# GRU recurrence: hidden-state transpose moved to the vector engine, recurrent weights re-laid out, reset-gate input and candidate bias preloaded into PSUM by matmul

A Trainium2 kernel in raw Bass, reviewed for correctness before it was run.

## The reference

~~~python
import numpy as np
import jax
import jax.numpy as jnp
def _softmax(x, axis=-1):
    return jax.nn.softmax(x, axis=axis)
def _gelu(x):
    return jax.nn.gelu(x, approximate=True)
def _silu(x):
    return jax.nn.silu(x)
def _sigmoid(x):
    return jax.nn.sigmoid(x)
def _layernorm(x, axis=-1, eps=1e-05):
    m = jnp.mean(x, axis=axis, keepdims=True)
    v = jnp.var(x, axis=axis, keepdims=True)
    return (x - m) / jnp.sqrt(v + eps)
def _scatter_add(tgt, idx, src, axis=0):
    return tgt.at[idx].add(src)
def _segment_sum(src, seg, n):
    return jax.ops.segment_sum(src, seg, n)
kernel_name = 'mk_cond_resid_d2_seqx_r4_64bf8c'
def setup_inputs(seed: int=0):
    np.random.seed(seed)
    _w = jnp.asarray
    def _rec_inputs():
        import jax
        import jax.numpy as jnp
        _rk = jax.random.key(seed)
        x = -0.0003929 + 0.9999 * jax.random.normal(jax.random.fold_in(_rk, 1), (16, 256, 512), jnp.float32)
        _lenS = 256 - jax.random.randint(jax.random.fold_in(_rk, 7), (16,), 0, max(1, 256 // 4) + 1, jnp.int32)
        _lenS2 = 256 - jax.random.randint(jax.random.fold_in(_rk, 8), (16,), 0, max(1, 256 // 4) + 1, jnp.int32)
        cond_2048 = 0.00782532 + 1.00527 * jax.random.normal(jax.random.fold_in(_rk, 11), (16, 512), jnp.float32)
        return (x, cond_2048)
    x, cond_2048 = _rec_inputs()
    def _L0_cond_setup():
        import jax, jax.numpy as jnp
        import numpy as np
        HEADS = 16
        EPS = 1e-06
        def _rms_norm(x, g):
            xf = x.astype(jnp.float32)
            y = xf * jax.lax.rsqrt(jnp.mean(xf * xf, axis=-1, keepdims=True) + EPS)
            return y.astype(x.dtype) * g
        key = jax.random.key(seed)
        ks = jax.random.split(key, 6)
        b, n, dim, emb_dim = (4, 512, 512, 512)
        d_head = dim // HEADS
        return {'x': jax.random.normal(ks[0], (b, n, dim), jnp.float32), 'emb': jax.random.normal(ks[1], (b, 1, emb_dim), jnp.float32), 'W_emb': jax.random.normal(ks[2], (emb_dim, 2 * dim), jnp.float32) * emb_dim ** (-0.5), 'b_emb': jnp.zeros((2 * dim,), jnp.float32), 'g_norm': jnp.ones((dim,), jnp.float32), 'W_qkv': jax.random.normal(ks[3], (dim, 3 * dim), jnp.float32) * dim ** (-0.5), 'g_q': jnp.ones((d_head,), jnp.float32), 'g_k': jnp.ones((d_head,), jnp.float32), 'W_out': jax.random.normal(ks[4], (dim, dim), jnp.float32) * dim ** (-0.5)}
    _L0_cond_all = _L0_cond_setup()
    _L0_cond_in = {k: v for k, v in _L0_cond_all.items() if k in ('W_emb', 'b_emb', 'g_norm', 'W_qkv', 'g_q', 'g_k', 'W_out')}
    del _L0_cond_all
    def _L1_cond_setup():
        import jax, jax.numpy as jnp
        import numpy as np
        B, T, D = (16, 128, 512)
        key = jax.random.key(seed)
        k0, k1, k2, k3 = jax.random.split(key, 4)
        scale = 1.0 / np.sqrt(D)
        return {'initial_state': jax.random.normal(k0, (B, D), jnp.float32), 'inputs': jax.random.normal(k1, (B, T, D), jnp.float32), 'W_ih': jax.random.normal(k2, (D, 3 * D), jnp.float32) * scale, 'W_hh': jax.random.normal(k3, (D, 3 * D), jnp.float32) * scale, 'b_ih': jnp.zeros((3 * D,), jnp.float32), 'b_hh': jnp.zeros((3 * D,), jnp.float32)}
    _L1_cond_all = _L1_cond_setup()
    _L1_cond_in = {k: v for k, v in _L1_cond_all.items() if k in ('W_ih', 'W_hh', 'b_ih', 'b_hh')}
    del _L1_cond_all
    return {'x': x, 'cond_2048': cond_2048, 'L0_cond_W_emb': _L0_cond_in['W_emb'], 'L0_cond_b_emb': _L0_cond_in['b_emb'], 'L0_cond_g_norm': _L0_cond_in['g_norm'], 'L0_cond_W_qkv': _L0_cond_in['W_qkv'], 'L0_cond_g_q': _L0_cond_in['g_q'], 'L0_cond_g_k': _L0_cond_in['g_k'], 'L0_cond_W_out': _L0_cond_in['W_out'], 'L1_cond_W_ih': _L1_cond_in['W_ih'], 'L1_cond_W_hh': _L1_cond_in['W_hh'], 'L1_cond_b_ih': _L1_cond_in['b_ih'], 'L1_cond_b_hh': _L1_cond_in['b_hh']}
def reference(x, cond_2048, L0_cond_W_emb, L0_cond_b_emb, L0_cond_g_norm, L0_cond_W_qkv, L0_cond_g_q, L0_cond_g_k, L0_cond_W_out, L1_cond_W_ih, L1_cond_W_hh, L1_cond_b_ih, L1_cond_b_hh):
    import jax
    import jax.numpy as jnp
    def _L0_cond_ref(x, emb, W_emb, b_emb, g_norm, W_qkv, g_q, g_k, W_out):
        import jax, jax.numpy as jnp
        import numpy as np
        HEADS = 16
        EPS = 1e-06
        def _rms_norm(x, g):
            xf = x.astype(jnp.float32)
            y = xf * jax.lax.rsqrt(jnp.mean(xf * xf, axis=-1, keepdims=True) + EPS)
            return y.astype(x.dtype) * g
        b, n, dim = x.shape
        h = HEADS
        d = dim // h
        scale_shift = emb @ W_emb + b_emb
        scale, shift = jnp.split(scale_shift, 2, axis=-1)
        xn = _rms_norm(x, g_norm) * (1.0 + scale) + shift
        qkv = xn @ W_qkv
        qkv = qkv.reshape(b, n, 3, h, d)
        q, k, v = jnp.moveaxis(qkv, 2, 0)
        q = jnp.swapaxes(q, 1, 2)
        k = jnp.swapaxes(k, 1, 2)
        v = jnp.swapaxes(v, 1, 2)
        q = _rms_norm(q, g_q)
        k = _rms_norm(k, g_k)
        logits = jnp.einsum('bhqd,bhkd->bhqk', q, k) * d ** (-0.5)
        attn = jax.nn.softmax(logits, axis=-1)
        o = jnp.einsum('bhqk,bhkd->bhqd', attn, v)
        o = jnp.swapaxes(o, 1, 2).reshape(b, n, dim)
        return o + o @ W_out
    def _L1_cond_ref(initial_state, inputs, W_ih, W_hh, b_ih, b_hh):
        import jax, jax.numpy as jnp
        import numpy as np
        B, T, D = (16, 128, 512)
        def cell(h, x):
            gi = x @ W_ih + b_ih
            gh = h @ W_hh + b_hh
            i_r, i_z, i_n = jnp.split(gi, 3, axis=-1)
            h_r, h_z, h_n = jnp.split(gh, 3, axis=-1)
            r = jax.nn.sigmoid(i_r + h_r)
            z = jax.nn.sigmoid(i_z + h_z)
            n = jnp.tanh(i_n + r * h_n)
            h_new = (1.0 - z) * n + z * h
            return (h_new, h_new)
        xs = jnp.swapaxes(inputs, 0, 1)
        _, hs = jax.lax.scan(cell, initial_state, xs)
        return jnp.swapaxes(hs, 0, 1)
    x = x + _L0_cond_ref(x, cond_2048[:, None, :], L0_cond_W_emb, L0_cond_b_emb, L0_cond_g_norm, L0_cond_W_qkv, L0_cond_g_q, L0_cond_g_k, L0_cond_W_out)
    x = x + _L1_cond_ref(cond_2048, x, L1_cond_W_ih, L1_cond_W_hh, L1_cond_b_ih, L1_cond_b_hh)
    return x
_drawn_inputs = setup_inputs
def setup_inputs(seed=0):
    import zlib
    import numpy as np
    out = dict(_drawn_inputs(seed))
    spreads = {'L0_cond_b_emb': (0.0, 0.1),
     'L0_cond_g_norm': (1.0, 0.2),
     'L0_cond_g_q': (1.0, 0.6),
     'L0_cond_g_k': (1.0, 0.6),
     'L1_cond_b_ih': (0.0, 0.311),
     'L1_cond_b_hh': (0.0, 0.499)}
    factors = {}
    for name, (base, spread) in spreads.items():
        noise = np.random.default_rng([zlib.crc32(name.encode()), seed]).standard_normal(out[name].shape)
        drawn = base * np.exp(spread * noise) if base else spread * noise
        out[name] = jnp.asarray(drawn.astype(out[name].dtype))
    for name, factor in factors.items():
        out[name] = (out[name] * factor).astype(out[name].dtype)
    return out
~~~

## The kernel before

This version passed the check below.

~~~python
from contextlib import ExitStack
import concourse.bass as bass
from concourse import mybir
F32 = mybir.dt.float32
ALU = mybir.AluOpType
ACT = mybir.ActivationFunctionType
AXX = mybir.AxisListType.X
NB = 16
T = 256
D = 512
NH = 16
DH = 32
KC = 4
ST = 8
NT = T // ST
EPS = 1e-6
class Sem:
    def __init__(self, handle):
        self.h = handle
        self.n = 0
    def up(self, k):
        self.n += k
        return (self, self.n)
class Queues:
    def __init__(self):
        self.q = {}
    def put(self, engine, fn, waits, sem, k):
        tok = sem.up(k) if sem is not None else None
        self.q.setdefault(engine, []).append((list(waits), fn, sem, k))
        return tok
    def emit(self, engine, eng):
        reached = {}
        for waits, fn, sem, k in self.q.get(engine, []):
            for tok in waits:
                if tok is None:
                    continue
                s, v = tok
                if reached.get(id(s), 0) < v:
                    eng.wait_ge(s.h, v)
                    reached[id(s)] = v
            ins = fn(eng)
            if sem is not None:
                ins.then_inc(sem.h, k)
def cond_resid_kernel(nc, x, cond, W_emb, b_emb, g_norm, W_qkv, g_q, g_k, W_out, W_ih, W_hh, b_ih, b_hh, out):
    scr = nc.dram_tensor("scr", [NT, 128, 4 * D], F32, kind="Internal").ap()
    with ExitStack() as ctx:
        def sb(name, shape):
            return ctx.enter_context(nc.sbuf_tensor(name, shape, F32))
        def sem(name):
            return Sem(ctx.enter_context(nc.semaphore(name)))
        Q = Queues()
        def pe(fn, *waits, inc=None):
            return Q.put("pe", fn, waits, inc, 1)
        def dve(fn, *waits, inc=None):
            return Q.put("dve", fn, waits, inc, 1)
        def act(fn, *waits, inc=None):
            return Q.put("act", fn, waits, inc, 1)
        before = [None]
        def pool(fn, *waits, inc):
            before[0] = Q.put("pool", fn, [before[0], *waits], inc, 1)
            return before[0]
        def dma(dst, src, *waits, inc):
            return Q.put("sp", lambda e: e.dma_start(dst, src), waits, inc, 16)
        oT = sb("oT", [128, KC, T, NB])
        wA = sb("wA", [128, KC, 3 * D])
        wout = sb("wout", [128, KC, D])
        wih = sb("wih", [128, KC, 3 * D])
        ident = sb("ident", [128, 128])
        Aff = sb("Aff", [128, KC, NB])
        Shf = sb("Shf", [128, KC, NB])
        condT = sb("condT", [128, KC, NB])
        cnat = oT[0:NB, 0, 0:32, :].rearrange("p t b -> p (t b)")
        vnat = oT[0:14, 0, 32:40, :].rearrange("p t b -> p (t b)")
        vT = sb("vT", [128, 14])
        bembc = vT[:, 0:8]
        gnc = vT[:, 8:12]
        gqk = vT[:, 12:14]
        gqs = sb("gqs", [128, 1])
        ssx = sb("ssx", [128, 2])
        msx = sb("msx", [128, 2])
        rx = sb("rx", [128, 2])
        ssq = sb("ssq", [128, 2, NH])
        msq = sb("msq", [128, 2, NH])
        rq = sb("rq", [128, 2, NH])
        mh = sb("mh", [128, NH])
        nmx = sb("nmx", [128, 2, 4])
        rsum = sb("rsum", [128, 2, 4])
        rinv = sb("rinv", [128, 2, 4])
        R = sb("R", [128, 20992])
        top = [0]
        def region(n):
            a = top[0]
            top[0] += n
            assert top[0] <= 20992
            return R[:, a:a + n]
        xb = region(1024).rearrange("p (i d) -> p i d", i=2)
        xnT = region(1024).rearrange("p (c t) -> p c t", c=KC)
        V = region(2048).rearrange("p (e i d) -> p e i d", e=2, i=2)
        raw = region(2048).rearrange("p (r d) -> p r d", r=4)
        sq = region(1024).rearrange("p (r d) -> p r d", r=2)
        qT = region(2048).rearrange("p (e c t) -> p e c t", e=2, c=KC)
        kT = region(512).rearrange("p (c t) -> p c t", c=KC)
        kbd = region(8192).rearrange("p (e c j t) -> p e c j t", e=2, c=KC, j=4)
        P = region(2048).rearrange("p (e j t) -> p e j t", e=2, j=4)
        PT = region(1024).rearrange("p (j k t) -> p j k t", j=4, k=2)
        rB = sb("rB", [128, 2, 128])
        rTs = sb("rTs", [128, 2, 128])
        wemb = kbd.rearrange("p e c j t -> p (e c j t)")[:, 0:KC * 2 * D].rearrange("p (c n) -> p c n", c=KC)
        top[0] = 0
        GI = region(8192).rearrange("p (e s g f) -> p e s g f", e=2, s=ST, g=4)
        outG = region(2048).rearrange("p (e s f) -> p e s f", e=2, s=ST)
        nat = region(4096).rearrange("p (e n) -> p e n", e=2)
        xnat = region(1024).rearrange("p (e n) -> p e n", e=2)
        x1T = region(1024).rearrange("p (e c t) -> p e c t", e=2, c=KC)
        bias = region(1536)
        bhh = outG.rearrange("p e s f -> p (e s f)")[:, 0:3 * D]
        hG = region(256).rearrange("p (e f) -> p e f", e=2)
        hT = region(128)
        bhn = region(128)
        tmp = region(128 * 9).rearrange("p (k f) -> p k f", k=9)
        v_ar, v_r, v_u, v_v, v_w, v_n, v_az, v_z, v_d = (tmp[:, k, :] for k in range(9))
        ps = ctx.enter_context(nc.psum_tensor("ps", [128, 8, 512], F32))
        pS = [ps[:, 2 * e:2 * e + 2, :].rearrange("p a (j t) -> p (a j) t", t=T) for e in range(2)]
        pP = ps[:, 4:6, :].rearrange("p a (j k t) -> p (a j) k t", j=2, k=2)
        pO = [ps[:, 6, 128 * e:128 * e + 128] for e in range(2)]
        pR = [ps[:, 6, 256 + 128 * e:384 + 128 * e] for e in range(2)]
        pM = ps[:, 7, :]
        s_lc = sem("s_lc")
        s_lwe = sem("s_lwe")
        s_lw = sem("s_lw")
        s_lwo = sem("s_lwo")
        s_lwh = sem("s_lwh")
        s_x = sem("s_x")
        s_id = sem("s_id")
        s_k0 = sem("s_k0")
        s_cT = sem("s_cT")
        s_cTs = sem("s_cTs")
        s_ss = sem("s_ss")
        s_aff = sem("s_aff")
        s_ssx = sem("s_ssx")
        s_rx = sem("s_rx")
        s_xs = sem("s_xs")
        s_xT = sem("s_xT")
        s_xn = sem("s_xn")
        s_qkv = sem("s_qkv")
        s_raw = sem("s_raw")
        s_sq = sem("s_sq")
        s_red = sem("s_red")
        s_rq = sem("s_rq")
        s_nrm = sem("s_nrm")
        s_qT = sem("s_qT")
        s_qTs = sem("s_qTs")
        s_kTs = sem("s_kTs")
        s_kbd = sem("s_kbd")
        s_v = sem("s_v")
        s_S = sem("s_S")
        s_mx = sem("s_mx")
        s_ex = sem("s_ex")
        s_ri = sem("s_ri")
        s_rb = sem("s_rb")
        s_P = sem("s_P")
        s_pa = sem("s_pa")
        s_pd = sem("s_pd")
        s_rT = sem("s_rT")
        s_pv = sem("s_pv")
        s_o = sem("s_o")
        dma(cnat, cond, inc=s_lc)
        t_we = dma(wemb, W_emb.rearrange("(c p) n -> p c n", p=128), inc=s_lwe)
        dma(vnat[0:8, :], b_emb.rearrange("(c p) -> c p", p=128), inc=s_lc)
        dma(vnat[8:12, :], g_norm.rearrange("(c p) -> c p", p=128), inc=s_lc)
        for j in range(4):
            dma(vnat[12:13, 32 * j:32 * j + 32], g_q.rearrange("(o p) -> o p", o=1), inc=s_lc)
            t_cs = dma(vnat[13:14, 32 * j:32 * j + 32], g_k.rearrange("(o p) -> o p", o=1), inc=s_lc)
        t_id0 = pool(lambda e: e.memset(ident[:, :], 0.0), inc=s_id)
        t_id = pool(lambda e: e.affine_select(out=ident[:, :], in_=ident[:, :], compare_op=ALU.not_equal, fill=1.0,
                                              base=0, pattern=[[-1, 128]], channel_multiplier=1), t_id0, inc=s_id)
        t_mh = pool(lambda e: e.memset(mh[:, :], -0.5), inc=s_id)
        xtok = {}
        def x_load(b):
            xtok["x"] = dma(xb, x[b].rearrange("(i p) d -> p i d", p=128), xtok.get("xT"), inc=s_x)
        def x_square(b):
            for i in range(2):
                r = sqn[0] % 2
                sqn[0] += 1
                xtok["ssx"] = act(lambda e, i=i, r=r: e.activation(sq[:, r, :], xb[:, i, :], ACT.Square,
                                                                   accum_out=ssx[:, i:i + 1]),
                                  xtok["x"], sqfree.get(r), xtok.get("rx"), inc=s_ssx)
                sqfree[r] = xtok["ssx"]
            t = pool(lambda e: e.tensor_scalar(msx[:, :], ssx[:, :], 1.0 / D, EPS, ALU.mult, ALU.add),
                     xtok["ssx"], xtok.get("rx"), inc=s_rx)
            xtok["rx"] = pool(lambda e: e.tensor_tensor(rx[:, :], msx[:, :], mh[:, 0:2], ALU.pow),
                              t, t_mh, xtok.get("xs"), inc=s_rx)
        def x_scale(b):
            for i in range(2):
                xtok["xs"] = dve(lambda e, i=i: e.tensor_scalar(xb[:, i, :], xb[:, i, :], rx[:, i:i + 1], None, ALU.mult),
                                 xtok["rx"], inc=s_xs)
        misc = {"free": []}
        def x_transpose(b, half):
            v = pM.rearrange("p (c t) -> p c t", c=2)
            waits = [xtok["xs"], t_id, *misc["free"]]
            for k in range(2):
                for i in range(2):
                    c = 2 * half + k
                    last = k == 1 and i == 1
                    tok = pe(lambda e, k=k, i=i, c=c: e.transpose(v[:, k, 128 * i:128 * i + 128],
                                                                  xb[:, i, 128 * c:128 * c + 128], ident[:, :]),
                             *waits, inc=s_xT if last else None)
            if half:
                xtok["xT"] = tok
            for k in range(2):
                c = 2 * half + k
                xtok["xn"] = dve(lambda e, k=k, c=c: e.tensor_scalar(xnT[:, c, :], v[:, k, :], Aff[:, c, b:b + 1],
                                                                     Shf[:, c, b:b + 1], ALU.mult, ALU.add),
                                 tok, t_aff, xtok.get("qkv"), inc=s_xn)
            misc["free"] = [xtok["xn"]]
        sqn = [0]
        sqfree = {}
        rawn = [0]
        rawfree = {}
        redfree = {}
        gtok = {}
        ready = {}
        kready = {}
        used = {}
        def project(b, i, g):
            waits = [xtok["xn"], t_w, *misc["free"]]
            for c in range(KC):
                tok = pe(lambda e, c=c: e.matmul(pM[:, :], xnT[:, c, 128 * i:128 * i + 128],
                                                 wA[:, c, g * D:(g + 1) * D], start=(c == 0), stop=(c == KC - 1)),
                         *waits, inc=s_qkv if c == KC - 1 else None)
            xtok["qkv"] = tok
            if g == 2:
                t = act(lambda e: e.copy(V[:, b % 2, i, :], pM[:, :]), tok, used.get(("pv", b - 2)), inc=s_v)
                ready.setdefault(b, []).append(t)
                misc["free"] = [t]
                return
            r = rawn[0] % 4
            rawn[0] += 1
            t1 = act(lambda e: e.copy(raw[:, r, :], pM[:, :]), tok, rawfree.get(r), inc=s_raw)
            z = sqn[0] % 2
            sqn[0] += 1
            t2 = act(lambda e: e.activation(sq[:, z, :], pM[:, :], ACT.Square), tok, sqfree.get(z), inc=s_sq)
            misc["free"] = [t1, t2]
            z2 = r % 2
            t3 = dve(lambda e: e.tensor_reduce(ssq[:, z2, :], sq[:, z, :].rearrange("p (h d) -> p h d", d=DH), AXX,
                                               ALU.add), t2, redfree.get(z2), inc=s_red)
            sqfree[z] = t3
            t4 = pool(lambda e: e.tensor_scalar(msq[:, z2, :], ssq[:, z2, :], 1.0 / DH, EPS, ALU.mult, ALU.add),
                      t3, redfree.get(z2), inc=s_rq)
            t5 = pool(lambda e: e.tensor_tensor(rq[:, z2, :], msq[:, z2, :], mh[:, :], ALU.pow), t4, t_mh,
                      redfree.get(("n", z2)), inc=s_rq)
            redfree[z2] = t5
            gtok[(b, i, g)] = (r, z2, t1, t5)
        def normalize(b, i, g):
            r, z2, t1, t5 = gtok[(b, i, g)]
            rv = raw[:, r, :].rearrange("p (h d) -> p h d", d=DH)
            t6 = dve(lambda e: e.tensor_tensor(rv, rv, rq[:, z2, :].unsqueeze(2).to_broadcast([128, NH, DH]), ALU.mult),
                     t1, t5, inc=s_nrm)
            redfree[("n", z2)] = t6
            gtok[(b, i, g)] = (r, t6)
        def turn(b, i, g):
            r, t6 = gtok.pop((b, i, g))
            v = pM.rearrange("p (c t) -> p c t", c=KC)
            waits = [t6, t_id, *misc["free"]]
            for c in range(KC):
                tok = pe(lambda e, c=c: e.transpose(v[:, c, :], raw[:, r, 128 * c:128 * c + 128], ident[:, :]),
                         *waits, inc=s_qT if c == KC - 1 else None)
            rawfree[r] = tok
            if g == 0:
                t = dve(lambda e: e.tensor_scalar(qT[:, b % 2, :, 128 * i:128 * i + 128], v, gqs[:, 0:1], None, ALU.mult),
                        tok, t_gq, used.get(("S", b - 2)), inc=s_qTs)
                ready.setdefault(b, []).append(t)
                misc["free"] = [t]
                return
            t = act(lambda e: e.copy(kT, v), tok, kready.get("kbd"), inc=s_kTs)
            misc["free"] = [t]
            for j in range(4):
                t2 = dma(kbd[32 * j:32 * j + 32, b % 2, :, j, 128 * i:128 * i + 128], kT[32 * j:32 * j + 32, :, :],
                         t, t_kz, used.get(("S", b - 2)), inc=s_kbd)
            kready["kbd"] = t2
            ready.setdefault(b, []).append(t2)
        NU = NB * 8
        at = {}
        def unit(U):
            return U // 8, (U % 8) // 2, U % 2
        def a_scores(U):
            b, c, i = unit(U)
            e2 = U % 2
            for h in range(2):
                tok = pe(lambda e, h=h: e.matmul(ps[:, 2 * e2 + h, :], qT[:, b % 2, c, 128 * i:128 * i + 128],
                                                 kbd[:, b % 2, c, 2 * h:2 * h + 2, :].rearrange("p j t -> p (j t)"),
                                                 start=True, stop=True),
                         *ready[b], at.get(("ex", U - 2)), inc=s_S if h else None)
            at[("S", U)] = tok
            if U % 8 == 7:
                used[("S", b)] = tok
            at[("mx", U)] = dve(lambda e: e.tensor_reduce(nmx[:, e2, :], pS[e2], AXX, ALU.max, negate=True),
                                tok, at.get(("ex", U - 2)), inc=s_mx)
        def a_exp(U):
            e2 = U % 2
            for j in range(4):
                tok = act(lambda e, j=j: e.activation(P[:, e2, j, :], pS[e2][:, j, :], ACT.Exp, bias=nmx[:, e2, j:j + 1],
                                                      accum_out=rsum[:, e2, j:j + 1]),
                          at[("mx", U)], at.get(("T", U - 2)), at.get(("ri", U - 2)), inc=s_ex if j == 3 else None)
            at[("ex", U)] = tok
            at[("ri", U)] = dve(lambda e: e.reciprocal(rinv[:, e2, :], rsum[:, e2, :]), tok, at.get(("rb", U - 2)), inc=s_ri)
            at[("rb", U)] = dve(lambda e: e.tensor_copy(rB[:, e2, :].rearrange("p (j d) -> p j d", j=4),
                                                         rinv[:, e2, :].unsqueeze(2).to_broadcast([128, 4, DH])),
                                 at[("ri", U)], at.get(("rT", U - 2)), inc=s_rb)
        def a_turn(U):
            e2 = U % 2
            for j in range(4):
                for k in range(2):
                    tok = pe(lambda e, j=j, k=k: e.transpose(pP[:, j, k, :], P[:, e2, j, 128 * k:128 * k + 128], ident[:, :]),
                             at[("ex", U)], at.get(("pa", U - 1)), at.get(("pd", U - 1)),
                             inc=s_P if (j, k) == (3, 1) else None)
            at[("T", U)] = tok
            at[("rT", U)] = pe(lambda e: e.transpose(pR[e2], rB[:, e2, :], ident[:, :]), at[("rb", U)], at.get(("rc", U - 1)), at.get(("o", U - 1)), inc=s_rT)
            at[("pa", U)] = act(lambda e: e.copy(PT[:, 0:2, :, :], pP[:, 0:2, :, :]), at[("T", U)], at.get(("pv", U - 1)),
                                inc=s_pa)
            at[("pd", U)] = dve(lambda e: e.tensor_copy(PT[:, 2:4, :, :], pP[:, 2:4, :, :]), at[("T", U)],
                                at.get(("pv", U - 1)), inc=s_pd)
            at[("rc", U)] = act(lambda e: e.copy(rTs[:, e2, :], pR[e2]), at[("rT", U)], at.get(("o", U - 2)), inc=s_pa)
        def a_out(U):
            b, c, i = unit(U)
            e2 = U % 2
            for k in range(2):
                for j in range(4):
                    h = 4 * c + j
                    tok = pe(lambda e, j=j, k=k, h=h: e.matmul(pO[e2][32 * j:32 * j + 32, :],
                                                               V[:, b % 2, k, 32 * h:32 * h + 32], PT[:, j, k, :],
                                                               start=(k == 0), stop=(k == 1)),
                             at[("rc", U)], at[("pd", U)], at.get(("o", U - 1)),
                             inc=s_pv if (j, k) == (3, 1) else None)
            at[("pv", U)] = tok
            if U % 8 == 7:
                used[("pv", b)] = tok
            at[("o", U)] = dve(lambda e: e.tensor_tensor(oT[:, c, 128 * i:128 * i + 128, b], pO[e2], rTs[:, e2, :], ALU.mult),
                               tok, at[("rc", U)], inc=s_o)
        x_load(0)
        t_w = dma(wA[:, :, :], W_qkv.rearrange("(c p) n -> p c n", p=128), inc=s_lw)
        for c in range(KC):
            t_cT = pe(lambda e, c=c: e.transpose(pM[:, NB * c:NB * c + NB], cnat[:, 128 * c:128 * c + 128],
                                                 ident[0:NB, 0:NB]),
                      t_cs, t_id, inc=s_cT if c == KC - 1 else None)
        t_vT = pe(lambda e: e.transpose(pM[:, 128:142], vnat, ident[0:14, 0:14]), t_cs, inc=s_cT)
        t_vTs = dve(lambda e: e.tensor_copy(vT[:, :], pM[:, 128:142]), t_vT, inc=s_cTs)
        t_cTs = dve(lambda e: e.tensor_copy(condT[:, :, :], pM[:, 0:KC * NB].rearrange("p (c b) -> p c b", c=KC)),
                    t_cT, inc=s_cTs)
        pss = ps[:, 6, 0:2 * KC * NB].rearrange("p (m b) -> p m b", b=NB)
        for m in range(2 * KC):
            for c in range(KC):
                t_ss = pe(lambda e, m=m, c=c: e.matmul(pss[:, m, :], wemb[:, c, 128 * m:128 * m + 128], condT[:, c, :],
                                                       start=(c == 0), stop=(c == KC - 1)),
                          t_cTs, t_we, inc=s_ss if (m, c) == (2 * KC - 1, KC - 1) else None)
        t_a = dve(lambda e: e.tensor_tensor(Aff[:, :, :], pss[:, 0:KC, :],
                                            vT[:, 0:KC].unsqueeze(2).to_broadcast([128, KC, NB]), ALU.add),
                  t_ss, t_vTs, inc=s_aff)
        dve(lambda e: e.tensor_tensor(Shf[:, :, :], pss[:, KC:2 * KC, :],
                                      vT[:, KC:2 * KC].unsqueeze(2).to_broadcast([128, KC, NB]), ALU.add), inc=s_aff)
        t_gq0 = dve(lambda e: e.tensor_scalar(gqs[:, :], vT[:, 12:13], float(DH) ** -0.5, None, ALU.mult), inc=s_aff)
        t_gq = dve(lambda e: e.tensor_tensor(gqs[:, :], gqs[:, :], vT[:, 13:14], ALU.mult), t_gq0, inc=s_aff)
        t_aff = dve(lambda e: e.scalar_tensor_tensor(out=Aff[:, :, :], in0=Aff[:, :, :], scalar=1.0,
                                                     in1=gnc.unsqueeze(2).to_broadcast([128, KC, NB]),
                                                     op0=ALU.add, op1=ALU.mult), t_a, inc=s_aff)
        t_kz = pool(lambda e: e.memset(kbd, 0.0), t_ss, inc=s_k0)
        misc["free"] = [t_cTs]
        x_square(0)
        x_scale(0)
        x_transpose(0, 0)
        x_transpose(0, 1)
        x_load(1)
        t_wo = dma(wout[:, :, :], W_out.rearrange("(c p) n -> p c n", p=128), inc=s_lwo)
        t_wi = dma(wih[:, :, :], W_ih.rearrange("(c p) n -> p c n", p=128), inc=s_lwo)
        x_square(1)
        project(0, 0, 1)
        project(0, 0, 0)
        normalize(0, 0, 1)
        project(0, 1, 1)
        turn(0, 0, 1)
        normalize(0, 0, 0)
        project(0, 1, 0)
        turn(0, 0, 0)
        normalize(0, 1, 1)
        project(0, 0, 2)
        turn(0, 1, 1)
        normalize(0, 1, 0)
        project(0, 1, 2)
        turn(0, 1, 0)
        x_scale(1)
        x_transpose(1, 0)
        x_transpose(1, 1)
        def slots(b):
            n, m = b + 1, b + 2
            s = {k: [] for k in range(16)}
            def place(k, f, *a):
                s[k].append(lambda: f(*a))
            if m < NB:
                place(0, x_load, m)
            if n < NB:
                order = [(0, 1), (0, 0), (1, 1), (1, 0)]
                for k, (i, g) in enumerate(order):
                    place(2 * k + 2, normalize, n, i, g)
                    place(2 * k + 3, turn, n, i, g)
                    place(2 * k, project, n, i, g)
                place(8, project, n, 0, 2)
                place(10, project, n, 1, 2)
            if m < NB:
                place(6, x_square, m)
                place(10, x_scale, m)
                place(12, x_transpose, m, 0)
                place(14, x_transpose, m, 1)
            return s
        a_scores(0)
        a_exp(0)
        for U in range(NU):
            b = U // 8
            s = slots(b)
            u = U % 8
            if U + 1 < NU:
                a_scores(U + 1)
            if U:
                a_out(U - 1)
            for f in s.get(2 * u, []):
                f()
            a_turn(U)
            if U + 1 < NU:
                a_exp(U + 1)
            for f in s.get(2 * u + 1, []):
                f()
        a_out(NU - 1)
        t_A = [at[("o", NU - 1)], at[("ex", NU - 1)], at[("pv", NU - 1)], at[("pa", NU - 1)], at[("rc", NU - 1)],
               kready["kbd"], used[("S", NB - 1)]]
        s_bl = sem("s_bl")
        s_bz = sem("s_bz")
        s_b0 = sem("s_b0")
        s_xl = [sem("s_xl0"), sem("s_xl1")]
        s_op = sem("s_op")
        s_x1 = sem("s_x1")
        s_1T = sem("s_1T")
        s_1c = sem("s_1c")
        s_g = sem("s_g")
        s_gb = sem("s_gb")
        s_st = [sem("s_st0"), sem("s_st1")]
        s_gl = [sem("s_gl0"), sem("s_gl1")]
        s_rn = sem("s_rn")
        s_z = sem("s_z")
        s_ar = sem("s_ar")
        s_tr = sem("s_tr")
        s_u = sem("s_u")
        s_w = sem("s_w")
        s_n = sem("s_n")
        s_d = sem("s_d")
        s_az = sem("s_az")
        s_tz = sem("s_tz")
        s_h = sem("s_h")
        s_hT = sem("s_hT")
        s_hc = sem("s_hc")
        s_og = sem("s_og")
        s_out = [sem("s_out0"), sem("s_out1")]
        t_wh = dma(wA[:, :, :], W_hh.rearrange("(c p) n -> p c n", p=128), xtok["qkv"], inc=s_lwh)
        whh = wA[:, :, :].rearrange("p c (g n) -> p c g n", g=3)
        x_v = x.rearrange("b (t s) d -> t s b d", s=ST)
        bt = {}
        def load_x(tt):
            for s in range(ST):
                bt[("xl", tt)] = dma(xnat[16 * s:16 * s + 16, tt % 2, :], x_v[tt, s], *t_A, bt.get(("x1", tt - 2)), inc=s_xl[tt % 2])
        load_x(0)
        dma(bias, b_ih.rearrange("(o n) -> o n", o=1).to_broadcast([128, 3 * D]), *t_A, inc=s_bl)
        dma(bhh, b_hh.rearrange("(o n) -> o n", o=1).to_broadcast([128, 3 * D]), *t_A, inc=s_bl)
        for j in range(4):
            t_bl = dma(bhn[32 * j:32 * j + 32, :],
                       b_hh[2 * D + 128 * j:2 * D + 128 * j + 128].rearrange("(o n) -> o n", o=1).to_broadcast([32, 128]),
                       *t_A, inc=s_bl)
        t_hz = pool(lambda e: e.memset(hG, 0.0), *t_A, inc=s_bz)
        t_hz = pool(lambda e: e.memset(hT, 0.0), inc=s_bz)
        t_gz = pool(lambda e: e.memset(GI, 0.0), inc=s_bz)
        for j in range(4):
            t_h0 = dma(hG[32 * j:32 * j + 16, 1, :], cond[:, 128 * j:128 * j + 128], t_hz, inc=s_b0)
        s_bias = sem("s_bias")
        t_bias = dve(lambda e: e.tensor_tensor(bias[:, 0:2 * D], bias[:, 0:2 * D], bhh[:, 0:2 * D], ALU.add),
                     t_bl, *t_A, inc=s_bias)
        bt[("hc", -1)] = act(lambda e: e.copy(hT.rearrange("p (c b) -> p c b", c=KC)[:, :, 0:NB], condT[:, :, :]), t_hz,
                             inc=s_hc)
        bt[("h", -1)] = t_h0
        F = [ps[:, 3, :], ps[:, 4, :], ps[:, 5, :]]
        ffree = {}
        fn = [0]
        def filler_bank():
            k = fn[0] % 2
            fn[0] += 1
            return k
        def f_out(tt, c):
            if c == 0:
                bt["ob"] = filler_bank()
            k = bt["ob"]
            tok = pe(lambda e: e.matmul(F[k], oT[:, c, ST * tt:ST * tt + ST, :].rearrange("p s b -> p (s b)"),
                                        wout[:, c, :], start=(c == 0), stop=(c == KC - 1)),
                     *t_A, t_wo1, ffree.get(k), inc=s_op if c == KC - 1 else None)
            if c == KC - 1:
                t = dve(lambda e: e.tensor_tensor(nat[:, tt % 2, 3 * D:4 * D], F[k], xnat[:, tt % 2, :], ALU.add), tok,
                        bt[("xl", tt)], bt.get(("st", tt - 2)), bt.get(("1T", tt - 2)), inc=s_x1)
                ffree[k] = t
                bt[("x1", tt)] = t
                if tt + 2 < NT:
                    load_x(tt + 2)
        def f_turn(tt):
            v = F[2].rearrange("p (c t) -> p c t", c=KC)
            for c in range(KC):
                tok = pe(lambda e, c=c: e.transpose(v[:, c, :], nat[:, tt % 2, 3 * D + 128 * c:3 * D + 128 * c + 128],
                                                    ident[:, :]),
                         bt[("x1", tt)], bt.get(("1c", tt - 1)), inc=s_1T if c == KC - 1 else None)
            bt[("1T", tt)] = tok
            bt[("1c", tt)] = act(lambda e: e.copy(x1T[:, tt % 2, :, :], v), tok, bt.get(("gi", tt - 2)), inc=s_1c)
        def f_gate(tt, g, c):
            if c == 0:
                bt["gb"] = filler_bank()
            k = bt["gb"]
            tok = pe(lambda e: e.matmul(F[k], x1T[:, tt % 2, c, :], wih[:, c, g * D:(g + 1) * D], start=(c == 0),
                                        stop=(c == KC - 1)),
                     bt[("1c", tt)], t_wi, ffree.get(k), inc=s_g if c == KC - 1 else None)
            if c == KC - 1:
                t = dve(lambda e: e.tensor_tensor(nat[:, tt % 2, g * D:(g + 1) * D], F[k], bias[:, g * D:(g + 1) * D], ALU.add),
                        tok, t_bias, bt.get(("st", tt - 2)), inc=s_gb)
                ffree[k] = t
                bt[("gi", tt)] = tok
                if g == 2:
                    bt[("st", tt)] = dma(scr[tt], nat[:, tt % 2, :], t, bt[("x1", tt)], inc=s_st[tt % 2])
        def load_g(tt, *waits):
            v = scr[tt].rearrange("(s b) (g j f) -> j b s g f", s=ST, g=4, j=4)
            for j in range(4):
                for s in range(ST):
                    bt[("gl", tt)] = dma(GI[32 * j:32 * j + 16, tt % 2, s, :, :], v[j, :, s], bt[("st", tt)], t_gz, *waits,
inc=s_gl[tt % 2])
        def step(t, fill):
            tt, s = t // ST, t % ST
            e2 = tt % 2
            gi = GI[:, e2, s, :, :]
            hp, hn = hG[:, (t + 1) % 2, :], hG[:, t % 2, :]
            for c in range(KC):
                for j in range(4):
                    t_rn = pe(lambda e, c=c, j=j: e.matmul(ps[32 * j:32 * j + 32, 0, 0:256], hT[:, 32 * c:32 * c + 32],
                                                           whh[:, c, 0:3:2, 128 * j:128 * j + 128],
                                                           start=(c == 0), stop=(c == KC - 1)),
                              bt[("hc", t - 1)], t_wh, *(t_A if t == 0 else []), bt.get(("u", t - 1)),
                              inc=s_rn if (c, j) == (KC - 1, 3) else None)
            for c in range(KC):
                for j in range(4):
                    t_zz = pe(lambda e, c=c, j=j: e.matmul(ps[32 * j:32 * j + 32, 1, 0:128], hT[:, 32 * c:32 * c + 32],
                                                           whh[:, c, 1, 128 * j:128 * j + 128],
                                                           start=(c == 0), stop=(c == KC - 1)),
                              bt.get(("az", t - 1)), inc=s_z if (c, j) == (KC - 1, 3) else None)
            t_a1 = dve(lambda e: e.tensor_tensor(v_ar, ps[:, 0, 0:128], gi[:, 0, :], ALU.add), t_rn, bt[("gl", tt)],
                       bt.get(("tr", t - 1)), inc=s_ar)
            bt[("tr", t)] = act(lambda e: e.activation(v_r, v_ar, ACT.Tanh, scale=0.5), t_a1, bt.get(("v", t - 1)), inc=s_tr)
            bt[("u", t)] = dve(lambda e: e.tensor_tensor(v_u, ps[:, 0, 128:256], bhn, ALU.add), t_bl, bt.get(("v", t - 1)),
                               inc=s_u)
            bt[("v", t)] = dve(lambda e: e.scalar_tensor_tensor(out=v_v, in0=v_r, scalar=1.0, in1=v_u, op0=ALU.add,
                                                                op1=ALU.mult), bt[("tr", t)], bt[("u", t)], inc=s_u)
            t_w1 = dve(lambda e: e.scalar_tensor_tensor(out=v_w, in0=v_v, scalar=0.5, in1=gi[:, 2, :], op0=ALU.mult,
                                                        op1=ALU.add), bt[("v", t)], bt.get(("n", t - 1)), inc=s_w)
            bt[("n", t)] = act(lambda e: e.activation(v_n, v_w, ACT.Tanh), t_w1, bt.get(("h", t - 1)), inc=s_n)
            bt[("az", t)] = dve(lambda e: e.tensor_tensor(v_az, ps[:, 1, 0:128], gi[:, 1, :], ALU.add), t_zz,
                                bt.get(("tz", t - 1)), inc=s_az)
            bt[("tz", t)] = act(lambda e: e.activation(v_z, v_az, ACT.Tanh, scale=0.5), bt[("az", t)], inc=s_tz)
            t_d1 = dve(lambda e: e.tensor_tensor(v_d, hp, v_n, ALU.subtract), bt[("n", t)], bt[("h", t - 1)], inc=s_d)
            t_d2 = dve(lambda e: e.scalar_tensor_tensor(out=v_d, in0=v_z, scalar=1.0, in1=v_d, op0=ALU.add, op1=ALU.mult),
                       t_d1, bt[("tz", t)], inc=s_d)
            bt[("h", t)] = dve(lambda e: e.scalar_tensor_tensor(out=hn, in0=v_d, scalar=0.5, in1=v_n, op0=ALU.mult,
                                                                op1=ALU.add),
                               t_d2, bt.get(("hT", t - 2)), bt.get(("og", t - 2)), inc=s_h)
            for f in fill:
                f()
            if t < T - 1:
                bt[("hT", t)] = pe(lambda e: e.transpose(ps[:, 2, 0:128], hn, ident[:, :]), bt[("h", t)],
                                   bt.get(("hc", t - 1)), inc=s_hT)
                bt[("hc", t)] = act(lambda e: e.copy(hT, ps[:, 2, 0:128]), bt[("hT", t)], inc=s_hc)
            bt[("og", t)] = pool(lambda e: e.tensor_tensor(outG[:, e2, s, :], hn, gi[:, 3, :], ALU.add), bt[("h", t)],
                                 bt[("gl", tt)], t_bias, bt.get(("out", tt - 2)), inc=s_og)
            if s == ST - 1:
                o_v = out.rearrange("b (t s) (j f) -> t j b s f", s=ST, j=4)
                for j in range(4):
                    bt[("out", tt)] = dma(o_v[tt, j], outG[32 * j:32 * j + 16, e2, :, :], bt[("og", t)], inc=s_out[tt % 2])
                if tt + 2 < NT:
                    load_g(tt + 2, bt[("og", t)], bt[("az", t)], bt[("h", t)])
        s_wi = sem("s_wi")
        for c in range(KC):
            t_wo1 = dve(lambda e, c=c: e.tensor_tensor(wout[:, c, 128 * c:128 * c + 128], wout[:, c, 128 * c:128 * c + 128],
                                                       ident[:, :], ALU.add), t_wi, t_id, inc=s_wi)
        load_x(1)
        for tt in range(2):
            for c in range(KC):
                f_out(tt, c)
            f_turn(tt)
            for g in range(3):
                for c in range(KC):
                    f_gate(tt, g, c)
            load_g(tt)
        for c in range(KC):
            f_out(2, c)
        f_turn(2)
        for tt in range(NT):
            gates = [lambda g=g, c=c: f_gate(tt + 2, g, c) for g in range(3) for c in range(KC)] if tt + 2 < NT else []
            outs = ([lambda c=c: f_out(tt + 3, c) for c in range(KC)] + [lambda: f_turn(tt + 3)]) if tt + 3 < NT else []
            plan = [gates[0:2], gates[2:4], gates[4:6], gates[6:8], gates[8:10], gates[10:12], outs[0:2], outs[2:4]]
            for s in range(ST):
                step(ST * tt + s, plan[s] + (outs[4:5] if s == 7 else []))
        block = ctx.enter_context(nc.Block())
        @block.sync
        def _(eng):
            Q.emit("sp", eng)
            for z in (*s_out, *s_st):
                eng.wait_ge(z.h, z.n)
        @block.tensor
        def _(eng):
            Q.emit("pe", eng)
        @block.vector
        def _(eng):
            Q.emit("dve", eng)
        @block.scalar
        def _(eng):
            Q.emit("act", eng)
        @block.gpsimd
        def _(eng):
            Q.emit("pool", eng)
_INS = ['x', 'cond_2048', 'L0_cond_W_emb', 'L0_cond_b_emb', 'L0_cond_g_norm', 'L0_cond_W_qkv', 'L0_cond_g_q',
        'L0_cond_g_k', 'L0_cond_W_out', 'L1_cond_W_ih', 'L1_cond_W_hh', 'L1_cond_b_ih', 'L1_cond_b_hh']
_OUTS = [((16, 256, 512), 'float32')]
def kernel(**inputs):
    import numpy as _np
    import concourse.bacc as _bacc
    from concourse import mybir as _mybir
    from concourse.bass_utils import run_bass_kernel_spmd as _run
    nc = _bacc.Bacc("TRN2", target_bir_lowering=False, num_devices=1)
    arrays, args = {}, []
    for name in _INS:
        a = _np.ascontiguousarray(inputs[name])
        arrays[f"in_{name}_dram"] = a
        args.append(nc.dram_tensor(f"in_{name}_dram", a.shape, _mybir.dt.from_np(a.dtype), kind="ExternalInput").ap())
    for i, (shape, dtype) in enumerate(_OUTS):
        dt = _mybir.dt.from_np(_np.dtype(dtype))
        args.append(nc.dram_tensor(f"out_{i}_dram", shape, dt, kind="ExternalOutput").ap())
    cond_resid_kernel(nc, *args)
    r = _run(nc, [arrays], core_ids=[0])
    got = tuple(r.results[0][f"out_{i}_dram"] for i in range(len(_OUTS)))
    return got[0]
~~~

## The change

The change shortens the serial chain of each of the 256 recurrent steps. The hidden state is transposed in 32x32 blocks on VectorE straight into `hT`, with `W_hh` loaded in the matching row order, so the PE transpose and the ScalarE copy disappear. The reset-gate input and the candidate's hidden bias are placed in PSUM bank 0 by two matmuls ahead of the recurrent ones, which then accumulate onto them, so two vector adds leave the chain. The bias goes through as three bf16 pieces that sum to its fp32 value, spread by a 0/1 selector matrix.

~~~diff
--- before.py
+++ after.py
@@ -1,8 +1,9 @@
 from contextlib import ExitStack
 import concourse.bass as bass
 from concourse import mybir
 F32 = mybir.dt.float32
+BF16 = mybir.dt.bfloat16
 ALU = mybir.AluOpType
 ACT = mybir.ActivationFunctionType
 AXX = mybir.AxisListType.X
 NB = 16
@@ -43,10 +44,10 @@
                 ins.then_inc(sem.h, k)
 def cond_resid_kernel(nc, x, cond, W_emb, b_emb, g_norm, W_qkv, g_q, g_k, W_out, W_ih, W_hh, b_ih, b_hh, out):
     scr = nc.dram_tensor("scr", [NT, 128, 4 * D], F32, kind="Internal").ap()
     with ExitStack() as ctx:
-        def sb(name, shape):
-            return ctx.enter_context(nc.sbuf_tensor(name, shape, F32))
+        def sb(name, shape, dt=F32):
+            return ctx.enter_context(nc.sbuf_tensor(name, shape, dt))
         def sem(name):
             return Sem(ctx.enter_context(nc.semaphore(name)))
         Q = Queues()
         def pe(fn, *waits, inc=None):
@@ -103,8 +104,10 @@
         kbd = region(8192).rearrange("p (e c j t) -> p e c j t", e=2, c=KC, j=4)
         P = region(2048).rearrange("p (e j t) -> p e j t", e=2, j=4)
         PT = region(1024).rearrange("p (j k t) -> p j k t", j=4, k=2)
         rB = sb("rB", [128, 2, 128])
+        selb = sb("selb", [128, 128], BF16)
+        bsum = sb("bsum", [128, 128], BF16)
         rTs = sb("rTs", [128, 2, 128])
         wemb = kbd.rearrange("p e c j t -> p (e c j t)")[:, 0:KC * 2 * D].rearrange("p (c n) -> p c n", c=KC)
         top[0] = 0
         GI = region(8192).rearrange("p (e s g f) -> p e s g f", e=2, s=ST, g=4)
@@ -117,9 +120,9 @@
         hG = region(256).rearrange("p (e f) -> p e f", e=2)
         hT = region(128)
         bhn = region(128)
         tmp = region(128 * 9).rearrange("p (k f) -> p k f", k=9)
-        v_ar, v_r, v_u, v_v, v_w, v_n, v_az, v_z, v_d = (tmp[:, k, :] for k in range(9))
+        _, v_r, v_u, v_v, v_w, v_n, v_az, v_z, v_d = (tmp[:, k, :] for k in range(9))
         ps = ctx.enter_context(nc.psum_tensor("ps", [128, 8, 512], F32))
         pS = [ps[:, 2 * e:2 * e + 2, :].rearrange("p a (j t) -> p (a j) t", t=T) for e in range(2)]
         pP = ps[:, 4:6, :].rearrange("p a (j k t) -> p (a j) k t", j=2, k=2)
         pO = [ps[:, 6, 128 * e:128 * e + 128] for e in range(2)]
@@ -432,8 +435,9 @@
         t_A = [at[("o", NU - 1)], at[("ex", NU - 1)], at[("pv", NU - 1)], at[("pa", NU - 1)], at[("rc", NU - 1)],
                kready["kbd"], used[("S", NB - 1)]]
         s_bl = sem("s_bl")
         s_bz = sem("s_bz")
+        s_bn = sem("s_bn")
         s_b0 = sem("s_b0")
         s_xl = [sem("s_xl0"), sem("s_xl1")]
         s_op = sem("s_op")
         s_x1 = sem("s_x1")
@@ -457,9 +461,11 @@
         s_hT = sem("s_hT")
         s_hc = sem("s_hc")
         s_og = sem("s_og")
         s_out = [sem("s_out0"), sem("s_out1")]
-        t_wh = dma(wA[:, :, :], W_hh.rearrange("(c p) n -> p c n", p=128), xtok["qkv"], inc=s_lwh)
+        for j in range(4):
+            t_wh = dma(wA[32 * j:32 * j + 32, :, :], W_hh[128 * j:128 * j + 128, :].rearrange("(c f) n -> f c n", c=KC),
+                       xtok["qkv"], inc=s_lwh)
         whh = wA[:, :, :].rearrange("p c (g n) -> p c g n", g=3)
         x_v = x.rearrange("b (t s) d -> t s b d", s=ST)
         bt = {}
         def load_x(tt):
@@ -467,22 +473,36 @@
                 bt[("xl", tt)] = dma(xnat[16 * s:16 * s + 16, tt % 2, :], x_v[tt, s], *t_A, bt.get(("x1", tt - 2)), inc=s_xl[tt % 2])
         load_x(0)
         dma(bias, b_ih.rearrange("(o n) -> o n", o=1).to_broadcast([128, 3 * D]), *t_A, inc=s_bl)
         dma(bhh, b_hh.rearrange("(o n) -> o n", o=1).to_broadcast([128, 3 * D]), *t_A, inc=s_bl)
-        for j in range(4):
-            t_bl = dma(bhn[32 * j:32 * j + 32, :],
-                       b_hh[2 * D + 128 * j:2 * D + 128 * j + 128].rearrange("(o n) -> o n", o=1).to_broadcast([32, 128]),
-                       *t_A, inc=s_bl)
+        t_bz = dve(lambda e: e.memset(bhn, 0.0), *t_A, inc=s_bn)
+        for k in range(3):
+            t_bl = dma(bhn[32 * k:32 * k + 4, :], b_hh[2 * D:3 * D].rearrange("(j f) -> j f", j=4), t_bz, inc=s_bl)
+        parts = [v_r, v_u, v_v]
+        rest = [bhn, v_w, v_n]
+        t = t_bl
+        for k in range(3):
+            pk = parts[k].bitcast(BF16)[:, 0:128]
+            t = dve(lambda e, k=k, pk=pk: e.tensor_copy(pk, rest[k]), t, inc=s_bn)
+            if k < 2:
+                t = dve(lambda e, k=k, pk=pk: e.tensor_tensor(rest[k + 1], rest[k], pk, ALU.subtract), t, inc=s_bn)
+        t = dve(lambda e: e.memset(bsum[:, :], 0.0), t, inc=s_bn)
+        t2 = dve(lambda e: e.memset(selb[:, :], 0.0), t, inc=s_bn)
+        for k in range(3):
+            pk = parts[k].bitcast(BF16)[:, 0:128]
+            q = slice(32 * k, 32 * k + 32)
+            dve(lambda e, q=q, pk=pk: e.tensor_copy(bsum[q, :], pk[q, :]), t2, inc=s_bn)
+            t_bn = dve(lambda e, q=q, k=k: e.tensor_copy(selb[q, :].rearrange("p (j m) -> p j m", j=4),
+                                                         ident[q, 32 * k:32 * k + 4].unsqueeze(2).to_broadcast([32, 4, 32])),
+                       t2, t_id, inc=s_bn)
         t_hz = pool(lambda e: e.memset(hG, 0.0), *t_A, inc=s_bz)
-        t_hz = pool(lambda e: e.memset(hT, 0.0), inc=s_bz)
         t_gz = pool(lambda e: e.memset(GI, 0.0), inc=s_bz)
         for j in range(4):
             t_h0 = dma(hG[32 * j:32 * j + 16, 1, :], cond[:, 128 * j:128 * j + 128], t_hz, inc=s_b0)
         s_bias = sem("s_bias")
         t_bias = dve(lambda e: e.tensor_tensor(bias[:, 0:2 * D], bias[:, 0:2 * D], bhh[:, 0:2 * D], ALU.add),
                      t_bl, *t_A, inc=s_bias)
-        bt[("hc", -1)] = act(lambda e: e.copy(hT.rearrange("p (c b) -> p c b", c=KC)[:, :, 0:NB], condT[:, :, :]), t_hz,
-                             inc=s_hc)
+        bt[("hc", -1)] = dve(lambda e: e.transpose(hT, hG[:, 1, :]), t_h0, *t_A, inc=s_hc)
         bt[("h", -1)] = t_h0
         F = [ps[:, 3, :], ps[:, 4, :], ps[:, 5, :]]
         ffree = {}
         fn = [0]
@@ -531,8 +551,14 @@
             for j in range(4):
                 for s in range(ST):
                     bt[("gl", tt)] = dma(GI[32 * j:32 * j + 16, tt % 2, s, :, :], v[j, :, s], bt[("st", tt)], t_gz, *waits,
 inc=s_gl[tt % 2])
+        def inject(t):
+            pe(lambda e: e.matmul(ps[:, 0, 0:128], ident[:, :], GI[:, (t // ST) % 2, t % ST, 0, :], start=True, stop=False,
+                                  skip_group_check=True),
+               bt[("gl", t // ST)], bt.get(("v", t - 1)), *(t_A if t == 0 else []))
+            pe(lambda e: e.matmul(ps[:, 0, 128:256], selb[:, :], bsum[:, :], start=False, stop=False,
+                                  skip_group_check=True), t_bn)
         def step(t, fill):
             tt, s = t // ST, t % ST
             e2 = tt % 2
             gi = GI[:, e2, s, :, :]
@@ -540,24 +566,21 @@
             for c in range(KC):
                 for j in range(4):
                     t_rn = pe(lambda e, c=c, j=j: e.matmul(ps[32 * j:32 * j + 32, 0, 0:256], hT[:, 32 * c:32 * c + 32],
                                                            whh[:, c, 0:3:2, 128 * j:128 * j + 128],
-                                                           start=(c == 0), stop=(c == KC - 1)),
-                              bt[("hc", t - 1)], t_wh, *(t_A if t == 0 else []), bt.get(("u", t - 1)),
+                                                           start=False, stop=(c == KC - 1), skip_group_check=True),
+                              bt[("hc", t - 1)], t_wh,
                               inc=s_rn if (c, j) == (KC - 1, 3) else None)
             for c in range(KC):
                 for j in range(4):
                     t_zz = pe(lambda e, c=c, j=j: e.matmul(ps[32 * j:32 * j + 32, 1, 0:128], hT[:, 32 * c:32 * c + 32],
                                                            whh[:, c, 1, 128 * j:128 * j + 128],
                                                            start=(c == 0), stop=(c == KC - 1)),
                               bt.get(("az", t - 1)), inc=s_z if (c, j) == (KC - 1, 3) else None)
-            t_a1 = dve(lambda e: e.tensor_tensor(v_ar, ps[:, 0, 0:128], gi[:, 0, :], ALU.add), t_rn, bt[("gl", tt)],
-                       bt.get(("tr", t - 1)), inc=s_ar)
-            bt[("tr", t)] = act(lambda e: e.activation(v_r, v_ar, ACT.Tanh, scale=0.5), t_a1, bt.get(("v", t - 1)), inc=s_tr)
-            bt[("u", t)] = dve(lambda e: e.tensor_tensor(v_u, ps[:, 0, 128:256], bhn, ALU.add), t_bl, bt.get(("v", t - 1)),
-                               inc=s_u)
-            bt[("v", t)] = dve(lambda e: e.scalar_tensor_tensor(out=v_v, in0=v_r, scalar=1.0, in1=v_u, op0=ALU.add,
-                                                                op1=ALU.mult), bt[("tr", t)], bt[("u", t)], inc=s_u)
+            bt[("tr", t)] = act(lambda e: e.activation(v_r, ps[:, 0, 0:128], ACT.Tanh, scale=0.5), t_rn, bt.get(("v", t - 1)),
+                                inc=s_tr)
+            bt[("v", t)] = dve(lambda e: e.scalar_tensor_tensor(out=v_v, in0=v_r, scalar=1.0, in1=ps[:, 0, 128:256],
+                                                                op0=ALU.add, op1=ALU.mult), bt[("tr", t)], inc=s_u)
             t_w1 = dve(lambda e: e.scalar_tensor_tensor(out=v_w, in0=v_v, scalar=0.5, in1=gi[:, 2, :], op0=ALU.mult,
                                                         op1=ALU.add), bt[("v", t)], bt.get(("n", t - 1)), inc=s_w)
             bt[("n", t)] = act(lambda e: e.activation(v_n, v_w, ACT.Tanh), t_w1, bt.get(("h", t - 1)), inc=s_n)
             bt[("az", t)] = dve(lambda e: e.tensor_tensor(v_az, ps[:, 1, 0:128], gi[:, 1, :], ALU.add), t_zz,
@@ -567,15 +590,15 @@
             t_d2 = dve(lambda e: e.scalar_tensor_tensor(out=v_d, in0=v_z, scalar=1.0, in1=v_d, op0=ALU.add, op1=ALU.mult),
                        t_d1, bt[("tz", t)], inc=s_d)
             bt[("h", t)] = dve(lambda e: e.scalar_tensor_tensor(out=hn, in0=v_d, scalar=0.5, in1=v_n, op0=ALU.mult,
                                                                 op1=ALU.add),
-                               t_d2, bt.get(("hT", t - 2)), bt.get(("og", t - 2)), inc=s_h)
+                               t_d2, bt.get(("og", t - 2)), inc=s_h)
+            if t < T - 1:
+                bt[("hc", t)] = dve(lambda e: e.transpose(hT, hn), bt[("h", t)], t_zz, inc=s_hc)
             for f in fill:
                 f()
             if t < T - 1:
-                bt[("hT", t)] = pe(lambda e: e.transpose(ps[:, 2, 0:128], hn, ident[:, :]), bt[("h", t)],
-                                   bt.get(("hc", t - 1)), inc=s_hT)
-                bt[("hc", t)] = act(lambda e: e.copy(hT, ps[:, 2, 0:128]), bt[("hT", t)], inc=s_hc)
+                inject(t + 1)
             bt[("og", t)] = pool(lambda e: e.tensor_tensor(outG[:, e2, s, :], hn, gi[:, 3, :], ALU.add), bt[("h", t)],
                                  bt[("gl", tt)], t_bias, bt.get(("out", tt - 2)), inc=s_og)
             if s == ST - 1:
                 o_v = out.rearrange("b (t s) (j f) -> t j b s f", s=ST, j=4)
@@ -598,8 +621,9 @@
             load_g(tt)
         for c in range(KC):
             f_out(2, c)
         f_turn(2)
+        inject(0)
         for tt in range(NT):
             gates = [lambda g=g, c=c: f_gate(tt + 2, g, c) for g in range(3) for c in range(KC)] if tt + 2 < NT else []
             outs = ([lambda c=c: f_out(tt + 3, c) for c in range(KC)] + [lambda: f_turn(tt + 3)]) if tt + 3 < NT else []
             plan = [gates[0:2], gates[2:4], gates[4:6], gates[6:8], gates[8:10], gates[10:12], outs[0:2], outs[2:4]]
~~~

## The check

The check is the build for the chip, then a run in the instruction-level simulator with its race detector on. The run must end, and the outputs must be finite and agree with the reference within bounds. The ways it can end:

A. it passes
B. a data race: two accesses to the same memory (SBUF, PSUM or DRAM) that nothing orders, a PSUM bank conflict among them
C. a semaphore race: a wait that different increments can meet, or an increment or clear that is not ordered with a wait and can change what the wait sees
D. deadlock or hang: instructions wait on each other for ever, whether the build finds the cycle, the simulator stops, or the run times out
E. NaN or inf turns up in an output or on the way
F. wrong values: finite, but they differ from the reference by more than the check allows
G. a read of memory that was never written or still holds another tile's data, or an access out of bounds
H. the build refuses the kernel: no space, an operand or instruction that the hardware rules do not allow, or a check of the builder such as low-precision accumulation
I. the chip stops the program with an error

## The review, before the run

**Layout.** A blockwise transpose gives `hT[32j+p, 32c+b] = hG[32j+b, 32c+p]`, which is h[b, 128j+32c+p]. The weight load `W_hh[128*j:128*j+128, :].rearrange("(c f) n -> f c n", c=KC)` puts row 128j+32c+f at partition 32j+f, chunk c. The two agree, and four chunks cover all 512 rows. That DVE transposes 32x32 blocks independently is stated in the Trainium skill (VectorE: DVE Perf Modes). Rows 16..31 of each quadrant start as zeros from the memsets of `hG` and `GI` and stay finite.

**PSUM bank 0, the place deserving least trust.** `inject` issues an fp32 identity matmul on columns 0:128 with `start=True`. It then issues the bf16 selector matmul on 128:256 with `start=False`. The Trainium skill (PSUM — Partial Sum Buffer) says a first matmul clears the written-bits of the whole bank on the quadrants it writes. The second matmul therefore overwrites stale data and sets its bits. The 16 recurrent matmuls then find bits set on 0:256 and add. No other matmul starts a group in bank 0 during the recurrence.

**Bank 0 reuse.** `inject(t+1)` waits `("v", t)`, v(t) waits `("tr", t)`, and tr(t) waits `t_rn`. Both readers are therefore done and never overlap each other. `inject(0)` carries `t_A`, which also covers the step-0 matmuls that lost it, since they follow on the same PE queue.

**Selector.** `selb[32k+p, 32j+m]` is 1 only for p=j<4. `bhn[32k+j]` holds bias row j in each of three quadrants. The output at partition 32j+m is the sum of three pieces of b_hn[128j+f]. Rows 96..127 are zero from the memsets. Three bf16 pieces hold about 24 bits, so no meaningful precision is lost.

**Preparation chain.** The memset of `bhn` waits `t_A`, and its DMAs wait `t_bz`. `s_bl` totals 5x16=80 and is waited only at 80. The first split step waits `t_bl`, each later one waits the previous `s_bn` value, and `t_bn` is the last. The scratch in `v_r`, `v_u`, `v_v`, `v_w` and `v_n` is overwritten only after `t_rn(0)`, which follows the PE wait on `t_bn`.

**hT.** `e.transpose(hT, hn)` waits `h(t)` for its data and `t_zz` for the last PE reader. The next step's matmuls wait `hc(t)`. The dropped `hT(t-2)` wait on `hn` is covered: the reader is now an earlier DVE instruction whose completion PE has waited on.

**GI.** DVE no longer waits `gl` itself. Its reads of `gi[:,2]` and `gi[:,1]` follow `t_rn` and `t_zz`, and PE waited `gl` in `inject`. The refill by `load_g(tt+2)` waits h(t) of the chunk's last step, which follows the last inject of that slot through `t_rn`. The PE wait on `s_gl` precedes the next increments on that parity.

**Deadlock.** At the end of chunk tt, `inject` waits gl(tt+1). That load was queued at the end of chunk tt-1 and needs only st(tt+1) and that chunk's last step. Fill matmuls ahead of it wait on earlier DVE or ACT work. In the preamble, `t_bz`, the DMAs and the splits form a straight line.

**Space and operands.** SBUF comes to about 211.3 KB per partition against about 212,800 bytes, and the two additions cost 512. The new `scalar_tensor_tensor` has one PSUM input. Matmul dtypes match within each call, and the output is fp32. Residual build risk lies in the width-changing `bitcast(BF16)`, `skip_group_check` and the fp32 DVE transpose.

**Arithmetic.** v = (tanh(ar/2)+1)(h_n+b_hn), then 0.5v+i_n: unchanged. The `0:3:2` slice keeps r in columns 0:128 and n in 128:256. `bias` still adds b_hh only for r and z, so b_hn is counted once.

Chances: A 0.80, B 0.04, C 0.02, D 0.02, E 0.01, F 0.04, G 0.01, H 0.05, I 0.01.

Forecast: A

## The result

The version passed the check.

## Why

The run ended, and its outputs were finite and within bounds. No run above leaves a part out, so the mechanisms below come from the code; each slip is "not run".

**Accumulation in bank 0.** `inject` issues the identity matmul with `start=True` on columns 0:128 of all four quadrants. That clears the bank's written-bits, including those the last step left on 128:256. The selector matmul with `start=False` therefore overwrites 128:256. The recurrent matmuls, now `start=False` with `skip_group_check=True`, add to both halves. With `start=True` on the selector too, the bits of 0:128 would be cleared again and the first recurrent matmul would overwrite the reset-gate input. Keeping `start=(c == 0)` on the recurrent matmuls would discard both preloads.

**Reuse of bank 0.** ScalarE now reads 0:128 directly, and `("v", t)` reads 128:256 on VectorE. The wait of v on `bt[("tr", t)]` keeps the two readers of one bank apart. `inject(t+1)` waits `bt.get(("v", t - 1))` with its own t, which is v of the step just finished. A wait one step older could let PE write while ScalarE or VectorE still reads.

**Hidden state.** The block transpose puts h[b, 128j+32c+p] at `hT[32j+p, 32c+b]`. The load from `W_hh[128 * j:128 * j + 128, :].rearrange("(c f) n -> f c n", c=KC)` puts the same row at partition 32j+f, chunk c. The old `"(c p) n -> p c n"` load would have paired the wrong rows and given finite wrong values. The transpose waits `t_zz`, the last matmul that reads the old `hT`, and the next step waits `("hc", t)`.

**Gate inputs.** The direct VectorE wait on `gl` is gone. PE waits `bt[("gl", t // ST)]` in `inject`, and `t_rn` and `t_zz` carry that order to the reads of `gi[:, 2, :]` and `gi[:, 1, :]`. The refill waits h of the chunk's last step, which lies behind that slot's last inject.

**Padding rows.** The identity matmul contracts over all 128 rows of `GI`, 64 of which are never loaded. A NaN in one of them would reach every output row through 0 x NaN. The bytes under `GI` already hold finite attention data (`xb`, `xnT`, `V`, `raw`, `sq` and half of `qT`), and `e.memset(GI, 0.0)` before `load_g` makes those rows zero. `bsum` and `selb` are new tensors whose rows 96..127 no copy writes, so there the memsets are what keep unwritten memory out of the contraction.

**Bias preparation.** `s_bl` receives five DMAs, 80 in all, and is waited only at 80. `s_bn` counts 1 for the first memset, 5 for the split, 2 for the later memsets and 6 for the copies, so `t_bn` is 14. The first writes of steps into the scratch follow `t_rn` of step 0, which follows PE's wait on `t_bn`.

The pass shows that the build accepted the width-changing `bitcast(BF16)`, the fp32 vector transpose and the mixed group flags. It does not show the numerical margin, the time saved, or which slips the race detector would have caught.

## On a chip

The written-bit behaviour the preload relies on is reported as measured on trn2 silicon in the Trainium skill (PSUM — Partial Sum Buffer); that `start` maps to its first-matmul flag is inferred from how the code uses it. Nothing shown settles how the chip rounds an fp32 identity matmul, or confirms a 32x32 transpose of fp32 on VectorE, since the timing shown for that path is for bf16. The speed of the shorter chain is not run.

## The review in hindsight

The forecast was right. The deciding step was the bank 0 trace: it followed the written-bits through `start=True`, then the selector with `start=False`, then the recurrent matmuls, and it checked that nothing else starts a group in that bank. Pairing `hT[32j+p, 32c+b]` with the new `W_hh` load closed the other large risk, a finite but wrong product.

One point is left implicit. The review says of rows 16..31 of each quadrant that they start as zeros from the memsets and "stay finite", which is right. Before the change those rows of `GI` fed elementwise adds, and reached a PE operation only through the hidden state. Now they are contracted directly in the identity matmul, where a non-finite row reaches every output row. The memset of `GI`, over bytes that were already finite, closes this, but the review does not name the wider reach.

The residual build risk in `bitcast(BF16)`, `skip_group_check` and the fp32 transpose was left as a chance, because no line shown could close it; the build closed it.

## What to carry to other kernels

When a bias or gate input is preloaded into PSUM by matmul, trace the written-bits bank by bank and quadrant by quadrant: one start on the first matmul there, and none on any later matmul in that bank and quadrant, even one that should overwrite, until the sums are complete. When a value moves from an elementwise add to a contraction, check its padding rows again, because 0 x NaN reaches every output row. When a full transpose becomes a 32x32 block transpose, write out the index map and check the other operand's row order against it. When a direct wait is dropped, name the chain of waits that replaces it.
